# A change to a kernel

A Trainium2 kernel in raw Bass. Each change is traced through the code before it is run; then its result is given, and at the end why.

## The inputs

From the reference program:

~~~python
kernel_name = 'mk_decoder_preln_d2_seqx_r8_2e7b72'
~~~

The reference program's inputs, by name, type and shape:

~~~text
x: float32 [128, 64, 128]
ctx_1024: float32 [128, 64, 128]
mask_BxSxS2_ff0: float32 [128, 64, 64]
L0_attn_Wq: float32 [128, 1024]
L0_attn_Wkv: float32 [128, 128]
L0_attn_Wout: float32 [1024, 128]
L0_attn_bout: float32 [128]
L0_attn_rel_emb: float32 [32, 16]
L0_xattn_Wq: float32 [128, 128]
L0_xattn_bq: float32 [128]
L0_xattn_Wk: float32 [128, 128]
L0_xattn_bk: float32 [128]
L0_xattn_Wv: float32 [128, 128]
L0_xattn_bv: float32 [128]
L0_xattn_Wo: float32 [128, 128]
L0_xattn_bo: float32 [128]
L0_ffn_clip_x: float32 [1]
L0_ffn_clip_down: float32 [1]
L0_ffn_w_gate: float32 [352, 128]
L0_ffn_w_up: float32 [352, 128]
L0_ffn_w_down: float32 [128, 352]
L1_attn_norm1_w: float32 [128]
L1_attn_norm2_w: float32 [128]
L1_attn_g_wq: float32 [128, 128]
L1_attn_g_kv_down: float32 [128, 32]
L1_attn_g_k_up: float32 [32, 32]
L1_attn_g_v_up: float32 [32, 32]
L1_attn_g_wo: float32 [128, 128]
L1_attn_l_wq: float32 [128, 128]
L1_attn_l_wk: float32 [128, 32]
L1_attn_l_wv: float32 [128, 32]
L1_attn_l_wo: float32 [128, 128]
L1_xattn_Wq: float32 [128, 1024]
L1_xattn_bq: float32 [1024]
L1_xattn_Wk: float32 [128, 1024]
L1_xattn_bk: float32 [1024]
L1_xattn_Wv: float32 [128, 1024]
L1_xattn_bv: float32 [1024]
L1_xattn_Wo: float32 [1024, 128]
L1_xattn_bo: float32 [128]
L1_ffn_weight: float32 [128, 128]
L1_ffn_aux_weight1: float32 [128, 128]
L1_ffn_aux_weight2: float32 [128, 128]
L1_ffn_bias: float32 [128]
~~~

## The kernel

This version passes the check below. Parts that the changes do not touch are left out, as marked.

~~~python
from contextlib import ExitStack
import numpy as np
import concourse.bass as bass
from concourse import mybir
F32 = mybir.dt.float32
BF16 = mybir.dt.bfloat16
ALU = mybir.AluOpType
ACT = mybir.ActivationFunctionType
AX = mybir.AxisListType
P = 128
D = 128
S = 64
HEADS = 16
DH = 64
HD = 8
KVG = 4
WINDOW = 32
FF = 352
FCH = [(0, 128), (128, 128), (256, 96)]
GROUP = 4
QMAX = 127.0
MAGIC = 12582912.0
# ... lines 23 to 28 stand in the diff
    def put(name, a):
        nonlocal at
        full = np.zeros((P, a.shape[1]), np.float32)
        full[:a.shape[0]] = a
        CONSTS[name] = (at, a.shape[0], a.shape[1])
        cols.append(full)
        at += a.shape[1]
    put("ident", np.eye(P, dtype=np.float32))
    tok = np.arange(P) % S
    j = np.arange(S)
    put("causal_add", np.where(j[None, :] > tok[:, None], np.float32(NEG), np.float32(0)))
    n = np.maximum(np.arange(2 * S - 1) - (S - 1), 0)
    nf = np.maximum(n, 1).astype(np.float32)
# ... lines 42 to 50 stand in the diff
        inv = (np.float32(1.0) / np.float32(base) ** (np.arange(0, HD, 2, dtype=np.float32) / np.float32(HD))).astype(np.float32)
        freq = tok.astype(np.float32)[:, None] * inv[None, :]
        cos = np.repeat(np.cos(freq).astype(np.float32), 2, axis=1)
        sin = np.repeat(np.sin(freq).astype(np.float32), 2, axis=1)
        sin[:, 0::2] *= -1
        put(name, np.concatenate([cos, sin], axis=1))
    return np.concatenate(cols, axis=1)
constants()
CW = sum(w for _, _, w in CONSTS.values())
def after(eng, sem, t, back=0, per=1):
    if isinstance(t, int) and t - back < 0:
        return
    eng.wait_ge(sem, (t - back + 1) * per)
# ... lines 64 to 69 left out
def skewed(eng, n, pieces, unroll=2):
    deepest = max(lag for lag, _ in pieces)
    start = min(-(-(deepest + 4) // unroll) * unroll, n)
    def step(u, parity):
        for lag, piece in pieces:
            t = u - lag
            if not isinstance(t, int) or 0 <= t < n:
                piece(t, (parity - lag) % unroll)
    for u in range(start):
        step(u, u % unroll)
    if start < n:
        with eng.Fori(start // unroll, n // unroll) as i:
            for m in range(unroll):
                step(i * unroll + m, m)
    for u in range(n, n + deepest):
        step(u, u % unroll)
def tile_of(tensor, t):
    return tensor[:, t * D:(t + 1) * D] if isinstance(t, int) else tensor[:, bass.ds(t * D, D)]
def bcast(ap, pos, n):
    v = ap.unsqueeze(pos)
    shape = list(v.shape)
    shape[pos] = n
    return v.to_broadcast(shape)
def const(k, name):
    at, rows, width = CONSTS[name]
    return k["constant"][0:rows, at:at + width]
# ... lines 96 to 138 left out
def setup(k, res):
# ... lines 140 to 142 left out
    k["X"] = sb("x", [P, k["NT"] * D])
    k["H"] = sb("h", [P, k["NT"] * D])
    k["ones"] = sb("ones", [P, P])
# ... lines 146 to 152 left out
    k["a_bias"] = sb("a_bias", [P, 8, S])
# ... lines 154 to 173 left out
    with ExitStack() as ctx:
# ... lines 175 to 200 left out
        ident = const(k, "ident")
# ... lines 202 to 249 left out
        with nc.Block() as block:
            @block.sync
            def _(sp):
# ... lines 253 to 255 left out
                for c0 in range(0, k["NT"], 8):
                    n = min(8, k["NT"] - c0)
# ... lines 258 to 260 left out
                sp.wait_ge(x_loaded, 16 * -(-k["NT"] // 8))
# ... lines 262 to 267 left out
            def _(pool):
                pool.memset(k["ones"][:, :], 1.0).then_inc(cleared, 1)
# ... lines 270 to 277 left out
            def _(pe):
                pe.wait_ge(first_loaded, 32)
                toe = const(k, "toeplitz")
                for half in range(2):
                    for jj in range(S):
                        bank = pc if jj < 32 else pd
                        last = pe.matmul(bank[half * 64:half * 64 + 64, (jj % 32) * 16:(jj % 32) * 16 + 16],
                                         toe[:, S - 1 - jj:2 * S - 1 - jj], rel[:, :], start=True, stop=True)
# ... lines 286 to 288 left out
                for n, name in enumerate(("cwq", "cwk", "cwv", "cwo")):
                    pe.transpose(pa[:, n * D:(n + 1) * D], sq[name][:, :], ident)
                pe.transpose(pb[:, 0:D], sq["lw"][:, :], ident)
                pe.transpose(pb[0:32, D:2 * D], kvd[:, :], ident).then_inc(tposed, 1)
# ... lines 293 to 296 left out
                pe.matmul(pe_[:, 0:D], k["ones"][0:1, :], rows[0:1, 0, :], start=True, stop=True)
                pe.matmul(pe_[:, D:2 * D], k["ones"][0:1, :], rows[0:1, 1, :], start=True, stop=False)
                pe.matmul(pe_[:, D:2 * D], cbvB[:, :], k["c_wo"][:, :], start=False, stop=True)
                pe.matmul(pe_[:, 2 * D:3 * D], k["ones"][0:1, :], rows[0:1, 2, :], start=True, stop=False)
# ... lines 301 to 306 left out
                for n in range(6):
                    fn = FCH[n % 3][1]
                    bank = pf if n < 3 else pg
                    pe.transpose(bank[:, (n % 3) * D:(n % 3) * D + fn], fq[0:fn, n, 0:D], ident[0:fn, 0:fn])
                for c, (f0, fn) in enumerate(FCH):
                    pe.transpose(ph[0:fn, c * D:(c + 1) * D], fq[:, 6, f0:f0 + fn], ident)
                pe.matmul(ph[:, 3 * D:4 * D], k["ones"][:, :], fdiag[:, :], start=True, stop=True).then_inc(fT, 1)
            @block.vector
            def _(dve):
                dve.wait_ge(first_loaded, 32)
                dve.wait_ge(biasp, 1)
                causal = const(k, "causal_add")
                for half in range(2):
                    r = slice(half * 64, half * 64 + 64)
                    for n, bank in enumerate((pc, pd)):
                        src = bank[r, :].rearrange("p (j h e) -> p h j e", h=8, e=2)[:, :, :, half]
                        dve.scalar_tensor_tensor(out=k["a_bias"][r, :, n * 32:n * 32 + 32], in0=src, scalar=float(DH) ** 0.5,
                                                 in1=bcast(causal[r, n * 32:n * 32 + 32], 1, 8),
                                                 op0=ALU.mult, op1=ALU.add)
# ... lines 326 to 335 left out
                dve.tensor_scalar(cbvB[:, :], k["ones"][:, :], cbv[:, 0:1], None, ALU.mult).then_inc(bcol, 1)
                dve.tensor_tensor(xbvB[:, :, :], bcast(k["ones"][:, :], 1, 8), bcast(xbv[:, :], 2, P), ALU.mult).then_inc(bcol, 1)
# ... lines 338 to 348 left out
                link(dve.tensor_scalar(fscale[:, :], fmax[:, :], 1.0 / QMAX, None, ALU.mult))
                link(dve.reciprocal(finv[:, :], fscale[:, :]))
                for n, fn, w in parts:
                    ins = dve.tensor_scalar(fq[0:fn, n, 0:w], fw[0:fn, n, 0:w], finv[0:fn, n:n + 1], QMAX, ALU.mult, ALU.min)
# ... lines 353 to 361 left out
                dve.tensor_scalar(fdiag[:, :], ident, fscale[:, 6:7], None, ALU.mult).then_inc(fd, 1)
                dve.wait_ge(lat, 1)
                dve.tensor_scalar(k["s_w"][0][:, 0:D], raw_s[0][:, 0:D], nw[:, 0:1], None, ALU.mult)
                dve.tensor_scalar(k["s_w"][0][:, D:D + 64], pb[:, 256:320], nw[:, 0:1], None, ALU.mult)
                dve.tensor_scalar(k["s_w"][1][:, :], raw_s[1][:, :], nw[:, 1:2], None, ALU.mult)
# ... lines 367 to 395 left out
def norm_apply(norm, dve, src, t, s):
    after(dve, norm["rstd_done"], t)
    after(dve, norm["xT_psum"], t, 2)
    dve.tensor_scalar(norm["xn"][:, s, :], src, norm["mv"][:, s, 0:1], norm["rstd"][:, s:s + 1],
                      ALU.subtract, ALU.mult).then_inc(norm["xn_done"], 1)
def wide_attention(k, cross):
    nc, NT, X = k["nc"], k["NT"], k["X"]
    ident = const(k, "ident")
# ... lines 404 to 407 left out
    with ExitStack() as ctx:
# ... lines 409 to 413 left out
        sc = sb("sc", [P, 2, 2, 8, S])
# ... lines 415 to 418 left out
        oT = sb("oT", [P, 2, 8, 2, S])
# ... lines 420 to 431 left out
        zeroed = sem("zeroed")
        q_psum, q_done, k_done, v_psum, v_done = sem("q_psum"), sem("q"), sem("k"), sem("v_psum"), sem("v")
        s_psum, biased, max_done, shifted = sem("scores_psum"), sem("scores"), sem("row_max"), sem("shifted")
        exp_done, sum_done, inv_done, prob_done = sem("exp"), sem("row_sum"), sem("inverse"), sem("probs")
        p_psum, p_done, o_psum, o_done = sem("probsT_psum"), sem("probsT"), sem("outT_psum"), sem("outT")
        y_psum, xb_done, x_done = sem("y_psum"), sem("x_plus_bias"), sem("x")
        with nc.Block() as block:
            if cross:
                @block.sync
                def _(sp):
# ... lines 442 to 446 left out
                    skewed(sp, NT, [(0, load)])
            @block.tensor
            def _(pe):
                def turn(t, s):
# ... lines 451 to 457 left out
                    pe.transpose(misc[:, 0:P], norm["xn"][:, s, :], ident).then_inc(norm["xT_psum"], 1)
                    if cross:
                        pe.transpose(misc[:, P:2 * P], cx[:, s, :], ident).then_inc(cT_psum, 1)
# ... lines 461 to 483 left out
                def values(t, s):
# ... lines 485 to 488 left out
                def scores(t, s):
                    after(pe, q_done, t, per=4)
                    after(pe, k_done, t, per=8 if cross else 1)
                    for b in range(2):
                        for ch in range(8):
                            for half in range(2):
                                r = slice(half * 64, half * 64 + 64)
                                last = pe.matmul(qs[b][r, ch * S:(ch + 1) * S], qz[:, s, ch, b, r],
                                                 kT[:, s, ch if cross else 0, b * S:(b + 1) * S], start=True, stop=True)
                        last.then_inc(s_psum, 1)
                def turn_probs(t, s):
                    after(pe, prob_done, t)
                    if cross:
                        pe.wait_ge(k_done, 8 * (min(t + 2, NT) if isinstance(t, int) else t + 2))
                    for b in range(2):
                        after(pe, p_done, t, 1, per=2)
                        for q in range(4):
                            last = pe.transpose(pp[b][:, q * P:(q + 1) * P],
                                                sc[:, s, b, 2 * q:2 * q + 2, :].rearrange("p a b -> p (a b)"), ident)
                        last.then_inc(p_psum, 1)
                def attend(t, s):
                    if cross:
                        pe.wait_ge(v_done, 8 * (min(t + 2, NT) if isinstance(t, int) else t + 2))
                    else:
                        after(pe, v_done, t, per=4)
                    for b in range(2):
                        after(pe, o_done, t, 1, per=2)
                        pe.wait_ge(p_done, t * 2 + b + 1)
                        if cross:
                            for n in range(8):
                                for e in range(2):
                                    last = pe.matmul(oo[b][e * 64:e * 64 + 64, n * S:(n + 1) * S], vz[:, s, b, n, e, :],
                                                     pt[:, s, b, n * S:(n + 1) * S], start=True, stop=True)
# ... lines 522 to 525 left out
                def output(t, s):
# ... lines 527 to 531 left out
                    last.then_inc(y_psum, 1)
                pe.wait_ge(zeroed, 2)
                if cross:
                    skewed(pe, NT, [(4, turn_probs), (2, project_queries), (4, attend), (2, project_keys), (4, output),
                                    (2, values), (2, scores), (1, turn)])
                else:
                    skewed(pe, NT, [(4, turn_probs), (2, project_queries), (2, project_key_value), (4, attend),
                                    (2, scores), (4, output), (1, turn)])
            @block.scalar
            def _(act):
# ... lines 542 to 561 left out
                def values(t, s):
# ... lines 563 to 577 left out
                def turned(t, s):
# ... lines 579 to 585 left out
                def exponent(t, s):
# ... lines 587 to 593 left out
                def outT(t, s):
                    after(act, y_psum, t, 2)
                    for b in range(2):
                        act.wait_ge(o_psum, t * 2 + b + 1)
                        act.activation(oT[:, s, :, b, :], oo[b][:, :].rearrange("p (n i) -> p n i", i=S), ACT.Copy).then_inc(o_done, 1)
                if cross:
                    skewed(act, NT, [(4, probsT), (3, exponent), (4, outT), (2, keys), (2, values), (1, turned)])
                else:
                    skewed(act, NT, [(4, probsT), (2, queries), (2, key), (3, exponent), (4, outT), (2, values), (1, turned)])
            @block.vector
            def _(dve):
# ... lines 605 to 608 left out
                def queries(t, s):
                    after(dve, s_psum, t, 2, per=2)
                    for b in range(2):
                        dve.wait_ge(q_psum, t * 2 + b + 1)
                        for half in range(2):
                            r = slice(half * 64, half * 64 + 64)
                            for seq in range(2):
                                last = dve.tensor_tensor(qz[r, s, 4 * b:4 * b + 4, seq, half * 64:half * 64 + 64],
                                                         qs[b][r, :].rearrange("p (c q i) -> p c q i", c=4, q=2)[:, :, seq, :],
                                                         bcast(k["x_bq"][r, 4 * b:4 * b + 4], 2, S), ALU.add)
                            last.then_inc(q_done, 1)
                def softmax(t, s):
                    for b in range(2):
                        dve.wait_ge(s_psum, t * 2 + b + 1)
                        psum = qs[b][:, :].rearrange("p (c j) -> p c j", j=S)
                        m = mx[:, s, 8 * b:8 * b + 8]
                        if cross:
# ... lines 626 to 628 left out
                            dve.tensor_tensor(sc[:, s, b, :, :], psum, bcast(m, 2, S), ALU.subtract).then_inc(shifted, 1)
                        else:
                            after(dve, p_psum, t, 2, per=2)
                            dve.scalar_tensor_tensor(out=sc[:, s, b, :, :], in0=psum, scalar=scale, in1=k["a_bias"][:, :, :],
                                                     op0=ALU.mult, op1=ALU.add).then_inc(biased, 1)
# ... lines 634 to 636 left out
                            dve.tensor_tensor(sc[:, s, b, :, :], sc[:, s, b, :, :], bcast(m, 2, S), ALU.subtract).then_inc(shifted, 1)
# ... lines 638 to 643 left out
                def residual(t, s):
                    after(dve, y_psum, t)
# ... lines 646 to 650 left out
                dve.memset(qz[:, :, :, :, :], 0.0).then_inc(zeroed, 1)
                dve.memset(vz[:, :, :, :, :, :], 0.0).then_inc(zeroed, 1)
                if cross:
                    skewed(dve, NT, [(3, softmax), (2, queries), (3, sums), (0, measure), (1, apply), (3, copy_x), (4, residual)])
                else:
                    skewed(dve, NT, [(5, residual), (0, measure), (1, apply), (4, copy_x), (3, sums), (2, softmax)])
            @block.gpsimd
            def _(pool):
                def rsqrt(t, s):
                    norm_rsqrt(k, norm, pool, t, s)
                def normalise(t, s):
                    after(pool, inv_done, t)
                    v = sc[:, s, :, :, :].rearrange("p b c j -> p (b c) j")
                    pool.tensor_tensor(v, v, bcast(rs[:, s, :], 2, S), ALU.mult).then_inc(prob_done, 1)
                skewed(pool, NT, [(0, rsqrt), (3, normalise)])
def narrow_cross_attention(k):
    nc, NT, X = k["nc"], k["NT"], k["X"]
    ident = const(k, "ident")
    heads = const(k, "head_of_row")
    scale = float(HD) ** -0.5
    VW = HD + 1
    with ExitStack() as ctx:
# ... lines 673 to 676 left out
        mask = sb("mask", [P, 2, S])
        qz = sb("qz", [P, 2, 2, P])
        kt = sb("kt", [P, 2, 2, S])
        kz = sb("kz", [P, 2, 2, 8, S])
        vz = sb("vz", [P, 2, 8, 2, 2, VW])
        sc = sb("sc", [P, 2, HEADS, S])
# ... lines 683 to 694 left out
        zeroed, one = sem("zeroed"), sem("ones")
        cT_psum, cT_done, q_psum, q_done, k_done, kz_done = (sem("cT_psum"), sem("cT"), sem("qk_psum"), sem("q"),
                                                             sem("k"), sem("k_blocks"))
        v_psum, v_done, s_psum, biased, max_done, shifted = (sem("v_psum"), sem("v"), sem("scores_psum"), sem("scores"),
                                                             sem("row_max"), sem("shifted"))
        exp_done, p_psum, p_done, a_psum, inv_done, o_done = (sem("exp"), sem("probsT_psum"), sem("probsT"),
                                                              sem("av_psum"), sem("inverse"), sem("out"))
        oT_psum, oT_done, y_psum, xb_done, x_done = (sem("outT_psum"), sem("outT"), sem("y_psum"),
                                                     sem("x_plus_bias"), sem("x"))
        with nc.Block() as block:
            @block.sync
            def _(sp):
                def load(t, s):
# ... lines 708 to 711 left out
                    sp.dma_start(mask[:, s, :], k["dram"]["mask"][at, :]).then_inc(mask_in[s], 16)
                skewed(sp, NT, [(0, load)])
            @block.tensor
            def _(pe):
                def turn(t, s):
# ... lines 717 to 720 left out
                    pe.transpose(misc[:, 0:P], norm["xn"][:, s, :], ident).then_inc(norm["xT_psum"], 1)
                    pe.transpose(misc[:, P:2 * P], cx[:, s, :], ident).then_inc(cT_psum, 1)
                def project(t, s):
# ... lines 724 to 734 left out
                def project_values(t, s):
                    pe.wait_ge(cT_done, min(t + 2, NT) if isinstance(t, int) else t + 2)
                    after(pe, v_done, t, 1, per=4)
                    pe.matmul(misc[:, 2 * P:3 * P], cT[:, s, :], k["c_wv"][:, :], start=True, stop=True).then_inc(v_psum, 1)
                def scores(t, s):
                    after(pe, q_done, t, per=4)
                    for g in range(2):
                        pe.wait_ge(kz_done, t * 2 + g + 1)
                        after(pe, biased, t, 1, per=2)
                        pe.matmul(ss[g][:, :], qz[:, s, g, :], kz[:, s, g, :, :].rearrange("p h j -> p (h j)"),
                                  start=True, stop=True).then_inc(s_psum, 1)
                def turn_probs(t, s):
                    after(pe, exp_done, t)
                    for b in range(2):
                        after(pe, p_done, t, 1, per=2)
                        for n in range(4):
                            h = 8 * b + 2 * n
                            last = pe.transpose(pp[b][:, n * P:(n + 1) * P],
                                                sc[:, s, h:h + 2, :].rearrange("p a b -> p (a b)"), ident)
                        last.then_inc(p_psum, 1)
                def attend(t, s):
# ... lines 756 to 764 left out
                def turn_out(t, s):
                    after(pe, o_done, t)
                    after(pe, x_done, t, 1)
                    pe.transpose(yy[:, 0:P], o[:, s, :, :].rearrange("p h d -> p (h d)"), ident).then_inc(oT_psum, 1)
                def output(t, s):
                    after(pe, oT_done, t)
                    pe.matmul(yy[:, P:2 * P], oT[:, s, :], k["c_wo"][:, :], start=True, stop=True).then_inc(y_psum, 1)
                pe.wait_ge(zeroed, 3)
                pe.wait_ge(one, 2)
                skewed(pe, NT, [(6, turn_out), (5, turn_probs), (6, output), (2, project), (3, project_values), (5, attend),
                                (3, scores), (1, turn)])
            @block.scalar
            def _(act):
                def turned(t, s):
# ... lines 779 to 782 left out
                def values(t, s):
# ... lines 784 to 790 left out
                def exponent(t, s):
# ... lines 792 to 798 left out
                def outT(t, s):
                    after(act, oT_psum, t)
                    act.activation(oT[:, s, :], yy[:, 0:P], ACT.Copy).then_inc(oT_done, 1)
                def queries_keys(t, s):
# ... lines 803 to 810 left out
                    for b in range(2):
                        r = slice(b * 64, b * 64 + 64)
                        for g in range(2):
                            act.activation(qz[r, s, g, b * S:b * S + S], v[r, 0, g, b, :], ACT.Identity, bias=k["c_bq"][r, g:g + 1]).then_inc(q_done, 1)
                act.wait_ge(zeroed, 3)
                act.wait_ge(one, 2)
                skewed(act, NT, [(6, outT), (5, probsT), (2, queries_keys), (3, values), (4, exponent), (1, turned)])
            @block.vector
            def _(dve):
# ... lines 820 to 823 left out
                def softmax(t, s):
                    landed(dve, mask_in, t, s)
                    after(dve, p_psum, t, 2, per=2)
                    for g in range(2):
                        dve.wait_ge(s_psum, t * 2 + g + 1)
                        dve.scalar_tensor_tensor(out=sc[:, s, 8 * g:8 * g + 8, :], in0=ss[g][:, :].rearrange("p (h j) -> p h j", j=S),
                                                 scalar=scale, in1=bcast(mask[:, s, :], 1, 8),
                                                 op0=ALU.mult, op1=ALU.add).then_inc(biased, 1)
# ... lines 832 to 834 left out
                    dve.tensor_tensor(sc[:, s, :, :], sc[:, s, :, :], bcast(mx[:, s, :], 2, S), ALU.subtract).then_inc(shifted, 1)
                def normalise(t, s):
# ... lines 837 to 841 left out
                    dve.tensor_tensor(o[:, s, :, :], v[:, :, 0:HD], bcast(rs[:, s, :], 2, HD), ALU.mult).then_inc(o_done, 1)
                def residual(t, s):
                    after(dve, y_psum, t)
# ... lines 845 to 848 left out
                dve.memset(qz[:, :, :, :], 0.0).then_inc(zeroed, 1)
                dve.memset(vz[:, :, :, :, :, :], 0.0).then_inc(zeroed, 1)
                dve.memset(kz[:, :, :, :, :], 0.0).then_inc(zeroed, 1)
                dve.wait_ge(zeroed, 3)
# ... lines 853 to 855 left out
                skewed(dve, NT, [(4, softmax), (6, residual), (0, measure), (1, apply), (5, copy_x), (5, normalise)])
            @block.gpsimd
            def _(pool):
                def rsqrt(t, s):
                    norm_rsqrt(k, norm, pool, t, s)
                def blocks(t, s):
                    after(pool, k_done, t, per=4)
                    after(pool, s_psum, t, 2, per=2)
                    for g in range(2):
                        pool.tensor_tensor(kz[:, s, g, :, :], bcast(kt[:, s, g, :], 1, 8), bcast(heads, 2, S), ALU.mult).then_inc(kz_done, 1)
                pool.wait_ge(zeroed, 3)
                skewed(pool, NT, [(0, rsqrt), (2, blocks)])
def ffn(k):
    nc, NT, X, H = k["nc"], k["NT"], k["X"], k["H"]
    ident = const(k, "ident")
    NG = NT // GROUP
    GW = GROUP * P
    with ExitStack() as ctx:
        sb, ps, sem = allocator(nc, ctx, "ff")
        HT = sb("hidden", [P, 3, NT * P])
# ... lines 876 to 889 left out
        def scale_steps(dve, n, top_ready):
# ... lines 891 to 895 left out
            dve.scalar_tensor_tensor(out=sact[:, n:n + 1], in0=sig[:, n:n + 1], scalar=1.0 / QMAX, in1=alltop[:, n:n + 1],
                                     op0=ALU.mult, op1=ALU.mult).then_inc(scales[n], 1)
# ... lines 898 to 900 left out
        with nc.Block() as block:
            @block.scalar
            def _(act):
                act.activation(sig[:, :], k["f_clip"][:, :], ACT.Exp, scale=-1.0).then_inc(e_done, 1)
                act.activation(identb[:, :], ident, ACT.Copy)
            @block.vector
            def _(dve):
# ... lines 908 to 916 left out
                def apply(g, s):
                    after(dve, rstd_done, g)
                    for n in range(GROUP):
                        t = g * GROUP + n
                        dve.tensor_scalar(tile_of(H, t), tile_of(X, t), mv[:, s, n, 0:1], rstd[:, s, n:n + 1],
                                          ALU.subtract, ALU.mult).then_inc(normed, 1)
                dve.memset(amax[:, :], 0.0).then_inc(cleared, 1)
                skewed(dve, NG, [(2, apply), (0, statistics), (0, mean_variance)])
                dve.wait_ge(normed, NT)
# ... lines 926 to 929 left out
                dve.tensor_scalar(sgate[:, :], k["f_sg"][:, :], sact[:, 0:1], None, ALU.mult)
                dve.tensor_scalar(sup[:, :], k["f_su"][:, :], sact[:, 0:1], None, ALU.mult)
            @block.gpsimd
            def _(pool):
                def rsqrt(g, s):
                    after(pool, mv_done, g, per=GROUP)
                    pool.tensor_tensor(ve[:, s, :], mv[:, s, :, 1], bcast(k["eps_ln"][:, 0], 1, GROUP), ALU.add).then_inc(ve_done, 1)
# ... lines 937 to 939 left out
                skewed(pool, NG, [(0, rsqrt)])
                pool.wait_ge(top_done, 1)
                pool.partition_all_reduce(alltop[:, 0:1], top[:, 0:1], P, bass.bass_isa.ReduceOp.max).then_inc(all_done, 1)
        with ExitStack() as c2:
# ... lines 944 to 952 left out
            g_psum, u_psum, s_done, h_done = sem2("gate_psum"), sem2("up_psum"), sem2("silu"), sem2("hidden")
# ... lines 954 to 956 left out
            with nc.Block() as block:
                @block.vector
                def _(dve):
                    def clip_high(g, s):
                        dve.tensor_scalar(xr[:, s, :], group_of(H, g), sinv[:, 0:1], QMAX, ALU.mult, ALU.min).then_inc(r1, 1)
# ... lines 962 to 968 left out
                    def hidden(c):
                        f0, fn = FCH[c]
                        def piece(g, s):
# ... lines 972 to 974 left out
                            dve.scalar_tensor_tensor(out=HT[0:fn, c, cols], in0=up[c][0:fn, :], scalar=sup[0:fn, c:c + 1],
                                                     in1=sil[0:fn, c, :], op0=ALU.mult, op1=ALU.mult).then_inc(h_done, 1)
                        return piece
                    skewed(dve, NG, [(3, hidden(0)), (0, clip_high), (3, hidden(1)), (0, clip_low), (3, hidden(2)), (0, integers)])
# ... lines 979 to 986 left out
                    dve.tensor_scalar(sdown[:, :], k["f_sd"][:, :], sact[:, 1:2], None, ALU.mult)
# ... lines 988 to 992 left out
                def _(pe):
                    def turn(g, s):
# ... lines 995 to 1006 left out
                    skewed(pe, NG, [(1, turn), (2, products)])
                @block.scalar
                def _(act):
                    def turned(g, s):
# ... lines 1011 to 1018 left out
                    skewed(act, NG, [(1, turned), (2, silu)])
        with ExitStack() as c3:
# ... lines 1021 to 1025 left out
            r1, r2, q_done, y_psum, scaled, x_done = sem3("clip_high"), sem3("rounded"), sem3("quantised"), sem3("y_psum"), sem3("scaled"), sem3("x")
            with nc.Block() as block:
                @block.vector
                def _(dve):
                    def clip_high(g, s):
                        cols = slice(g * GW, (g + 1) * GW) if isinstance(g, int) else bass.ds(g * GW, GW)
                        after(dve, q_done, g, 2, per=3)
                        for c, (f0, fn) in enumerate(FCH):
                            dve.tensor_scalar(hr[0:fn, s, c, :], HT[0:fn, c, cols], sinv[0:fn, 1:2], QMAX, ALU.mult, ALU.min).then_inc(r1, 1)
# ... lines 1035 to 1038 left out
                    def scale_down(g, s):
                        after(dve, y_psum, g)
                        dve.tensor_tensor(yt[:, s, :].rearrange("p (n c) -> p n c", n=GROUP),
                                          yp[s][:, :].rearrange("p (n c) -> p n c", n=GROUP), bcast(sdown[:, :], 1, GROUP),
                                          ALU.mult).then_inc(scaled, 1)
                    def residual_x(g, s):
                        after(dve, scaled, g)
                        dve.tensor_tensor(group_of(X, g), group_of(X, g), yt[:, s, :], ALU.add).then_inc(x_done, 1)
                    skewed(dve, NG, [(0, clip_high), (3, scale_down), (0, clip_low), (3, residual_x)])
                @block.scalar
                def _(act):
                    def integers(g, s):
                        after(act, r2, g, per=3)
                        after(act, y_psum, g, 2)
                        for c, (f0, fn) in enumerate(FCH):
                            act.activation(hq[0:fn, s, c, :], hr[0:fn, s, c, :], ACT.Copy, bias=-MAGIC).then_inc(q_done, 1)
                    skewed(act, NG, [(1, integers)])
                @block.tensor
                def _(pe):
                    def down(g, s):
                        after(pe, q_done, g, per=3)
                        after(pe, scaled, g, 2)
                        for n in range(GROUP):
                            for c, (f0, fn) in enumerate(FCH):
                                last = pe.matmul(yp[s][:, n * P:(n + 1) * P], hq[0:fn, s, c, n * P:(n + 1) * P],
                                                 k["f_wd"][0:fn, c, :], start=(c == 0), stop=(c == 2))
                        last.then_inc(y_psum, 1)
                    skewed(pe, NG, [(2, down)])
def narrow_self_attention(k, local):
# ... lines 1068 to 1074 stand in the diff
    NQK = HEADS + KVG
    with ExitStack() as ctx:
        sb, ps, sem = allocator(nc, ctx, "lo" if local else "gl")
        stats, mv = sb("stats", [P, 2, 6]), sb("mv", [P, 2, 2])
        ve, rstd = sb("ve", [P, 2]), sb("rstd", [P, 2])
        rstats, rmv = sb("rstats", [P, 2, 6]), sb("rmv", [P, 2, 2])
        ms, rms = sb("ms", [P, 2]), sb("rms", [P, 2])
        hn = sb("hn", [P, 2, D])
        hT = sb("hT", [P, 2, P])
        rc, rsn = sb("rc", [P, 2, NQK, HD]), sb("rsn", [P, 2, NQK, HD])
        rot, sq = sb("rot", [P, 2, NQK, HD]), sb("sq", [P, 2, NQK, HD])
        qk_ms, qk_r = sb("qk_ms", [P, 2, NQK]), sb("qk_r", [P, 2, NQK])
        qn = sb("qn", [P, 2, 4, 4, HD])
        kn = sb("kn", [P, 2, KVG, HD])
        qT = sb("qT", [P, 2, 2, 4, S])
        kz = sb("kz", [P, 2, 2, KVG, S])
        vz = sb("vz", [P, 4, 2, 2, 2, VW])
        pr = sb("pr", [P, 2, 8, 2, S])
        rs = sb("rs", [P, 2, HEADS])
        o = sb("o", [P, 2, HEADS, HD])
        oT = sb("oT", [P, 2, P])
        hsum = sb("hsum", [P, 2, D])
        misc, qkv, tq, tk, av, yy = ps("misc"), ps("qkv"), ps("tq"), ps("tk"), ps("av"), ps("yy")
# ... lines 1098 to 1105 stand in the diff
            if not local:
                @block.sync
                def _(sp):
                    load_late_weights(k, sp, late_loaded)
            @block.tensor
            def _(pe):
                def turn(t, four):
                    s = four % 2
                    after(pe, sg["normed"], t)
                    after(pe, sg["hT"], t, 1)
                    pe.transpose(misc[:, 0:P], hn[:, s, :], ident).then_inc(sg["hT_psum"], 1)
                def project(t, four):
# ... lines 1118 to 1123 left out
                def turn_queries_keys(t, four):
                    s = four % 2
                    after(pe, sg["qkn"], t, per=2)
                    after(pe, sg["qT"], t, 1)
                    after(pe, sg["k_blocks"], t, 1, per=KVG)
                    for r in range(4):
                        pe.transpose(tq[0:32, r * P:(r + 1) * P], qn[:, s, r, :, :].rearrange("p g d -> p (g d)"), ident)
                    pe.transpose(tk[0:32, 0:P], kn[:, s, :, :].rearrange("p g d -> p (g d)"), ident).then_inc(sg["qkT_psum"], 1)
                def scores(t, four):
                    s = four % 2
                    after(pe, sg["qT"], t)
                    after(pe, sg["k_blocks"], t, per=KVG)
                    for b in range(2):
                        after(pe, sg["exp"], t, 1, per=2)
                        for g in range(2):
                            last = pe.matmul(ss[b][:, g * 256:(g + 1) * 256],
                                             kz[:, s, b, 2 * g:2 * g + 2, :].rearrange("p g j -> p (g j)"),
                                             qT[:, s, b, :, :].rearrange("p r i -> p (r i)"), start=True, stop=True)
# ... lines 1142 to 1148 stand in the diff
                        for b in range(2):
                            last = pe.matmul(av[b * 64:b * 64 + 64, n * 2 * VW:(n + 1) * 2 * VW], pr[:, s, n, b, :],
                                             vz[:, four, n // 4, b, :, :].rearrange("p e d -> p (e d)"), start=True, stop=True)
                    last.then_inc(sg["av_psum"], 1)
                def turn_out(t, four):
                    s = four % 2
                    after(pe, sg["out"], t)
                    after(pe, sg["hsum"], t, 1)
                    pe.transpose(yy[:, 0:P], o[:, s, :, :].rearrange("p h d -> p (h d)"), ident).then_inc(sg["outT_psum"], 1)
                def output(t, four):
# ... lines 1159 to 1167 stand in the diff
                    s = four % 2
                    after(act, sg["hT_psum"], t)
                    after(act, sg["qkv_psum"], t, 2)
                    act.activation(hT[:, s, :], misc[:, 0:P], ACT.Copy).then_inc(sg["hT"], 1)
                def values(t, four):
                    s = four % 2
                    after(act, sg["sin"], t, per=2)
                    after(act, sg["av_psum"], t, 4)
                    for b in range(2):
                        for e in range(2):
                            act.activation(vz[e * 64:e * 64 + 64, four, :, b, e, 0:HD],
                                           qkv[b * 64:b * 64 + 64, D + 32:D + 64].rearrange("p (n e d) -> p n e d", n=2, e=2)[:, :, e, :],
                                           ACT.Copy).then_inc(sg["v"], 1)
                def queriesT(t, four):
                    s = four % 2
                    after(act, sg["qkT_psum"], t)
                    after(act, sg["scores_psum"], t, 2, per=2)
                    act.activation(qT[0:32, s, :, :, :].rearrange("p b r i -> p r b i"),
                                   tq[0:32, :].rearrange("p (r b i) -> p r b i", r=4, b=2), ACT.Copy).then_inc(sg["qT"], 1)
                def key_blocks(t, four):
                    s = four % 2
                    after(act, sg["qkT_psum"], t)
                    after(act, sg["scores_psum"], t, 2, per=2)
                    for g in range(KVG):
                        act.activation(kz[0:32, s, :, g, :], tk[0:32, 0:P].rearrange("p (b j) -> p b j", b=2), ACT.Copy,
                                       scale=groups[0:32, g:g + 1]).then_inc(sg["k_blocks"], 1)
                def exponent(t, four):
                    s = four % 2
                    after(act, sg["av_psum"], t, 2)
                    for b in range(2):
                        act.wait_ge(sg["scores_psum"], t * 2 + b + 1)
                        act.activation(pr[:, s, :, b, :], ss[b][:, :].rearrange("p (n i) -> p n i", i=S), ACT.Exp,
                                       scale=HD * float(HD) ** -0.5).then_inc(sg["exp"], 1)
                def outT(t, four):
                    s = four % 2
# ... lines 1203 to 1209 stand in the diff
                    s = four % 2
                    dve.bn_stats(stats[:, s, :], tile_of(X, t)).then_inc(sg["stats"], 1)
                def hidden_mean(t, four):
                    s = four % 2
                    after(dve, sg["stats"], t)
                    after(dve, sg["rstd"], t, 2)
                    gate(k, dve)
                    dve.bn_aggr(mv[:, s, :], stats[:, s, :]).then_inc(sg["mean_var"], 1)
                def normed_hidden(t, four):
                    s = four % 2
                    after(dve, sg["rstd"], t)
                    dve.tensor_scalar(tile_of(H, t), tile_of(X, t), mv[:, s, 0:1], rstd[:, s:s + 1],
                                      ALU.subtract, ALU.mult).then_inc(sg["hidden"], 1)
                def rms_measure(t, four):
                    s = four % 2
                    if not local:
                        after(dve, sg["hidden"], t)
                        gate(k, dve)
                    dve.bn_stats(rstats[:, s, :], tile_of(H, t)).then_inc(sg["rms_stats"], 1)
                def rms_mean(t, four):
# ... lines 1230 to 1233 left out
                def rms_square(t, four):
# ... lines 1235 to 1237 left out
                    dve.scalar_tensor_tensor(out=ms[:, s:s + 1], in0=rmv[:, s, 0:1], scalar=rmv[:, s, 0:1], in1=rmv[:, s, 1:2],
                                             op0=ALU.mult, op1=ALU.add).then_inc(sg["mean_square"], 1)
                def rms_apply(t, four):
# ... lines 1241 to 1243 left out
                    dve.tensor_scalar(hn[:, s, :], tile_of(H, t), rms[:, s:s + 1], None, ALU.mult).then_inc(sg["normed"], 1)
                def rotate(t, four):
                    s = four % 2
                    after(dve, sg["qkv_psum"], t)
                    qk = qkv[:, 0:NQK * HD].rearrange("p (h d) -> p h d", d=HD)
                    pairs = qkv[:, 0:NQK * HD].rearrange("p (h i two) -> p h i two", i=4, two=2)
                    dve.tensor_tensor(rc[:, s, :, :], qk, bcast(rope[:, 0:HD], 1, NQK), ALU.mult).then_inc(sg["cos"], 1)
                    sn = rsn[:, s, :, :].rearrange("p h (i two) -> p h i two", two=2)
                    sin = rope[:, HD:2 * HD].rearrange("p (i two) -> p i two", two=2)
                    for n in range(2):
                        dve.tensor_tensor(sn[:, :, :, n], pairs[:, :, :, 1 - n], bcast(sin[:, :, n], 1, NQK), ALU.mult).then_inc(sg["sin"], 1)
                def rotate_sum(t, four):
                    s = four % 2
# ... lines 1257 to 1267 stand in the diff
                    dve.tensor_tensor(sq[:, s, :, :], rot[:, s, :, :], rot[:, s, :, :], ALU.mult).then_inc(sg["squared"], 1)
                def qk_sum(t, four):
                    s = four % 2
                    after(dve, sg["squared"], t)
                    after(dve, sg["qk_r"], t, 2)
                    dve.tensor_reduce(qk_ms[:, s, :], sq[:, s, :, :], AX.X, ALU.add).then_inc(sg["qk_ms"], 1)
                def qk_apply(t, four):
                    s = four % 2
                    after(dve, sg["qk_r"], t)
                    after(dve, sg["qkT_psum"], t, 2)
                    q = rot[:, s, 0:HEADS, :].rearrange("p (g r) d -> p r g d", g=KVG)
                    r = qk_r[:, s, 0:HEADS].rearrange("p (g r) -> p r g", g=KVG)
                    dve.tensor_tensor(qn[:, s, :, :, :], q, bcast(r, 3, HD), ALU.mult).then_inc(sg["qkn"], 1)
                    dve.tensor_tensor(kn[:, s, :, :], rot[:, s, HEADS:NQK, :], bcast(qk_r[:, s, HEADS:NQK], 2, HD), ALU.mult).then_inc(sg["qkn"], 1)
                def invert_sums(t, four):
                    s = four % 2
                    after(dve, sg["av_psum"], t)
                    v = av[:, 0:HEADS * VW].rearrange("p (h d) -> p h d", d=VW)
                    dve.reciprocal(rs[:, s, :], v[:, :, HD]).then_inc(sg["inverse"], 1)
                def divide(t, four):
                    s = four % 2
                    v = av[:, 0:HEADS * VW].rearrange("p (h d) -> p h d", d=VW)
                    after(dve, sg["inverse"], t)
                    after(dve, sg["outT_psum"], t, 2)
                    dve.tensor_tensor(o[:, s, :, :], v[:, :, 0:HD], bcast(rs[:, s, :], 2, HD), ALU.mult).then_inc(sg["out"], 1)
                def residual(t, four):
                    s = four % 2
                    after(dve, sg["y_psum"], t)
                    if not local:
                        dve.tensor_tensor(tile_of(H, t), yy[:, P:2 * P], tile_of(H, t), ALU.add).then_inc(sg["hsum"], 1)
                    else:
                        dve.tensor_tensor(hsum[:, s, :], yy[:, P:2 * P], tile_of(H, t), ALU.add).then_inc(sg["hsum"], 1)
                def residual_x(t, four):
                    s = four % 2
                    if local:
                        after(dve, sg["hsum"], t)
                        dve.tensor_tensor(tile_of(X, t), hsum[:, s, :], tile_of(X, t), ALU.add).then_inc(sg["x"], 1)
                dve.memset(vz[:, :, :, :, :, :], 0.0).then_inc(sg["zeroed"], 1)
# ... lines 1306 to 1320 stand in the diff
                def rsqrt(t, four):
                    s = four % 2
                    after(pool, sg["mean_var"], t)
                    pool.tensor_tensor(ve[:, s:s + 1], mv[:, s, 1:2], k["eps_ln"][:, :], ALU.add).then_inc(sg["var_eps"], 1)
                    after(pool, sg["var_eps"], t)
                    after(pool, sg["hidden"], t, 2)
                    pool.tensor_tensor(rstd[:, s:s + 1], ve[:, s:s + 1], k["neg_half"][:, 0:1], ALU.pow).then_inc(sg["rstd"], 1)
                def rms_rsqrt(t, four):
                    s = four % 2
                    after(pool, sg["mean_square"], t)
                    pool.tensor_tensor(ms[:, s:s + 1], ms[:, s:s + 1], k["eps_rms"][:, :], ALU.add).then_inc(sg["rms_ve"], 1)
                    after(pool, sg["rms_ve"], t)
                    after(pool, sg["normed"], t, 2)
                    pool.tensor_tensor(rms[:, s:s + 1], ms[:, s:s + 1], k["neg_half"][:, 0:1], ALU.pow).then_inc(sg["rms"], 1)
                def qk_rsqrt(t, four):
# ... lines 1336 to 1339 left out
                    after(pool, sg["qkn"], t, 2, per=2)
                    pool.tensor_tensor(qk_r[:, s, :], qk_ms[:, s, :], k["neg_half"][:, 0:NQK], ALU.pow).then_inc(sg["qk_r"], 1)
                shift = 0 if local else 2
                front = [] if local else [(0, rsqrt)]
                skewed(pool, NT, front + [(shift, rms_rsqrt), (2 + shift, qk_rsqrt)], 4)
def last_layer(k):
    nc, NT, X = k["nc"], k["NT"], k["X"]
    NG, GW = NT // GROUP, GROUP * P
    ident = const(k, "ident")
    with ExitStack() as ctx:
# ... lines 1350 to 1360 left out
        xT_psum, xT_done, y_psum, tanh_done, back_psum = sem("xT_psum"), sem("xT"), sem("y_psum"), sem("tanh"), sem("back_psum")
        out_done, stored = sem("out"), [sem(f"stored{s}") for s in range(2)]
        with nc.Block() as block:
            @block.tensor
            def _(pe):
                def turn(g, s):
                    after(pe, normed, g, per=GROUP)
                    after(pe, xT_done, g, 2)
                    for n in range(GROUP):
                        last = pe.transpose(turned_ps[s][:, n * P:(n + 1) * P], xn[:, s, n, :], ident)
                    last.then_inc(xT_psum, 1)
                def product(g, s):
                    after(pe, xT_done, g)
                    after(pe, tanh_done, g, 2)
                    pe.matmul(product_ps[s][:, :], k["l_w"][:, :], xT[:, s, :], start=True, stop=True).then_inc(y_psum, 1)
                def turn_back(g, s):
                    after(pe, tanh_done, g)
                    after(pe, out_done, g, 2)
                    for n in range(GROUP):
                        last = pe.transpose(back_ps[s][:, n * P:(n + 1) * P], th[:, s, n * P:(n + 1) * P], ident)
                    last.then_inc(back_psum, 1)
                skewed(pe, NG, [(1, turn), (2, product), (3, turn_back)])
            @block.scalar
            def _(act):
                def turned(g, s):
                    after(act, xT_psum, g)
                    after(act, y_psum, g, 2)
                    act.activation(xT[:, s, :], turned_ps[s][:, :], ACT.Copy).then_inc(xT_done, 1)
                def tanh(g, s):
                    after(act, y_psum, g)
                    after(act, back_psum, g, 2)
                    act.activation(th[:, s, :], product_ps[s][:, :], ACT.Tanh, bias=k["l_bias"][:, 0:1]).then_inc(tanh_done, 1)
                skewed(act, NG, [(1, turned), (2, tanh)])
            @block.vector
            def _(dve):
# ... lines 1396 to 1404 left out
                def apply(g, s):
                    after(dve, rstd_done, g)
                    after(dve, xT_psum, g, 2)
                    for n in range(GROUP):
                        dve.tensor_scalar(xn[:, s, n, :], tile_of(X, g * GROUP + n), mv[:, s, n, 0:1], rstd[:, s, n:n + 1],
                                          ALU.subtract, ALU.mult).then_inc(normed, 1)
                def residual(g, s):
# ... lines 1412 to 1415 left out
                skewed(dve, NG, [(1, apply), (0, statistics), (4, residual), (0, mean_variance)])
            @block.gpsimd
            def _(pool):
                def rsqrt(g, s):
                    after(pool, mv_done, g, per=GROUP)
                    pool.tensor_tensor(ve[:, s, :], mv[:, s, :, 1], bcast(k["eps_ln"][:, 0], 1, GROUP), ALU.add).then_inc(ve_done, 1)
# ... lines 1422 to 1424 left out
                skewed(pool, NG, [(0, rsqrt)])
            @block.sync
            def _(sp):
# ... lines 1428 to 1432 left out
                skewed(sp, NG, [(0, store)])
# ... lines 1434 to 1441 left out
def build(nc, dram, tiles, stop=99):
    k = {"nc": nc, "dram": dram, "NT": tiles}
# ... lines 1444 to 1456 left out
def kernel(**inputs):
# ... lines 1458 to 1461 left out
    for name, a in list(inputs.items()) + [("constants", constants())]:
        a = np.ascontiguousarray(a)
# ... lines 1464 to 1466 left out
        dram["mask" if name.startswith("mask") else name] = nc.dram_tensor(
# ... lines 1468 to 1470 left out
    dram["out"] = nc.dram_tensor("out_dram", (tokens, D), F32, kind="ExternalOutput").ap()
# ... lines 1472 to 1474 left out
~~~

## The check

Each version is built for the chip and then run in the instruction-level simulator with its race detector on. The run must end, and the outputs must be finite and agree with the reference within bounds. A version can fail by a data race, a semaphore race, a deadlock, NaN or inf, wrong values, a read of memory that it has not written, or a refusal by the build. The simulator fills memory that was never written with NaN and refuses most reads of bytes that still belong to an earlier tile.

## Change 1, to the kernel above

~~~diff
--- before.py
+++ after.py
@@ -23,6 +23,7 @@
 EPS_LN = 1e-5
 EPS_RMS = 1e-6
 NEG = -3.0e38
+DROPPED = -1.0e30
 CONSTS = {}
 def constants():
     cols, at = [], 0
@@ -42,9 +43,9 @@
     large = 16 + (np.log(nf / np.float32(16)) / np.float32(np.log(128 / 16)) * 16).astype(np.int32)
     bucket = np.where(n < 16, n, np.minimum(large, 31))
     put("toeplitz", (np.arange(32)[:, None] == bucket[None, :]).astype(np.float32))
-    dist = j[None, :] - tok[:, None]
-    put("keep_global", (dist >= 0).astype(np.float32))
-    put("keep_local", ((dist >= 0) & (dist < WINDOW)).astype(np.float32))
+    dist = np.arange(-S, S)[:, None] - j[None, :]
+    for name, drop in (("mask_global", dist < 0), ("mask_local", (dist < 0) | (dist >= WINDOW))):
+        put(name, np.where(drop & (np.arange(P)[:, None] >= S), np.float32(DROPPED), np.float32(0)))
     put("head_of_row", ((np.arange(P) // HD % 8)[:, None] == np.arange(8)[None, :]).astype(np.float32))
     put("group_of_row", ((np.arange(32) // HD)[:, None] == np.arange(4)[None, :]).astype(np.float32))
     for name, base in (("rope_global", 1000000.0), ("rope_local", 10000.0)):
@@ -1068,7 +1069,7 @@
     nc, NT, X, H = k["nc"], k["NT"], k["X"], k["H"]
     ident = const(k, "ident")
     groups = const(k, "group_of_row")
-    keep = const(k, "keep_local" if local else "keep_global")
+    mask = const(k, "mask_local" if local else "mask_global")
     rope = const(k, "rope_local" if local else "rope_global")
     w, wo = k["s_w"][local], k["s_wo"][local]
     VW = HD + 1
@@ -1098,8 +1099,8 @@
         ss = [ps("ss0"), ps("ss1")]
         names = ("stats", "mean_var", "var_eps", "rstd", "hidden", "rms_stats", "rms_mean_var", "mean_square", "rms_ve",
                  "rms", "normed", "hT_psum", "hT", "qkv_psum", "cos", "sin", "rotated", "squared", "qk_ms", "qk_mse", "qk_r",
-                 "qkn", "v", "qkT_psum", "qT", "k_blocks", "scores_psum", "exp", "probs", "av_psum", "inverse", "out",
-                 "outT_psum", "outT", "y_psum", "hsum", "x", "zeroed", "ones")
+                 "qkn", "v", "qkT_psum", "qT", "k_blocks", "scores_psum", "exp", "av_psum", "inverse", "out",
+                 "outT_psum", "outT", "y_psum", "hsum", "x", "zeroed", "masked", "ones")
         sg = {n: sem(n) for n in names}
         late_loaded = sem("late_weights")
         with nc.Block() as block:
@@ -1142,7 +1143,7 @@
                         last.then_inc(sg["scores_psum"], 1)
                 def attend(t, four):
                     s = four % 2
-                    after(pe, sg["probs"], t)
+                    after(pe, sg["exp"], t, per=2)
                     after(pe, sg["v"], t, per=4)
                     after(pe, sg["out"], t, 1)
                     for n in range(8):
@@ -1159,9 +1160,9 @@
                     s = four % 2
                     after(pe, sg["outT"], t)
                     pe.matmul(yy[:, P:2 * P], oT[:, s, :], wo[:, :], start=True, stop=True).then_inc(sg["y_psum"], 1)
-                pe.wait_ge(sg["zeroed"], 3)
+                pe.wait_ge(sg["masked"], 8)
                 pe.wait_ge(sg["ones"], 2)
-                skewed(pe, NT, [(4, turn_queries_keys), (7, turn_out), (6, attend), (7, output), (2, project), (4, scores), (1, turn)], 4)
+                skewed(pe, NT, [(4, turn_queries_keys), (6, turn_out), (5, attend), (6, output), (2, project), (4, scores), (1, turn)], 4)
             @block.scalar
             def _(act):
                 def turned(t, four):
@@ -1203,7 +1204,7 @@
                     after(act, sg["outT_psum"], t)
                     act.activation(oT[:, s, :], yy[:, 0:P], ACT.Copy).then_inc(sg["outT"], 1)
                 act.wait_ge(sg["ones"], 2)
-                skewed(act, NT, [(4, queriesT), (7, outT), (4, key_blocks), (4, exponent), (2, values), (1, turned)], 4)
+                skewed(act, NT, [(4, queriesT), (6, outT), (4, key_blocks), (4, exponent), (2, values), (1, turned)], 4)
             @block.vector
             def _(dve):
                 def hidden(t, four):
@@ -1257,11 +1258,6 @@
                     after(dve, sg["sin"], t, per=2)
                     after(dve, sg["squared"], t, 2)
                     dve.tensor_tensor(rot[:, s, :, :], rc[:, s, :, :], rsn[:, s, :, :], ALU.add).then_inc(sg["rotated"], 1)
-                def drop(t, four):
-                    s = four % 2
-                    after(dve, sg["exp"], t, per=2)
-                    v = pr[:, s, :, :, :].rearrange("p n b i -> p (n b) i")
-                    dve.tensor_tensor(v, v, bcast(keep, 1, 16), ALU.mult).then_inc(sg["probs"], 1)
                 def qk_measure(t, four):
                     s = four % 2
                     after(dve, sg["rotated"], t)
@@ -1306,15 +1302,19 @@
                 dve.memset(qT[:, :, :, :, :], 0.0).then_inc(sg["zeroed"], 1)
                 dve.memset(kz[:, :, :, :, :], 0.0).then_inc(sg["zeroed"], 1)
                 dve.wait_ge(sg["zeroed"], 3)
+                for n in range(2):
+                    for b in range(2):
+                        dve.tensor_copy(qT[64:P, n, b, :, :], bcast(ident[64:P, 64:P], 1, 4)).then_inc(sg["masked"], 1)
+                        dve.tensor_copy(kz[64:P, n, b, :, :], bcast(mask[64:P, :], 1, KVG)).then_inc(sg["masked"], 1)
                 for e in range(2):
                     dve.memset(vz[e * 64:e * 64 + 64, :, :, :, e, HD].rearrange("p s n b -> p (s n) b"), 1.0).then_inc(sg["ones"], 1)
                 if local:
-                    skewed(dve, NT, [(4, qk_apply), (8, residual), (5, drop), (8, residual_x), (0, rms_measure), (6, invert_sums),
-                                     (0, rms_mean), (6, divide), (2, rotate), (0, rms_square), (2, rotate_sum),
+                    skewed(dve, NT, [(4, qk_apply), (7, residual), (0, rms_measure), (7, residual_x), (0, rms_mean), (5, invert_sums),
+                                     (5, divide), (2, rotate), (0, rms_square), (2, rotate_sum),
                                      (1, rms_apply), (2, qk_measure), (2, qk_sum)], 4)
                 else:
-                    skewed(dve, NT, [(6, qk_apply), (10, residual), (7, drop), (0, hidden), (8, invert_sums), (1, normed_hidden),
-                                     (8, divide), (0, hidden_mean), (4, rotate), (2, rms_measure), (4, rotate_sum), (2, rms_mean),
+                    skewed(dve, NT, [(6, qk_apply), (9, residual), (0, hidden), (1, normed_hidden), (7, invert_sums),
+                                     (7, divide), (0, hidden_mean), (4, rotate), (2, rms_measure), (4, rotate_sum), (2, rms_mean),
                                      (4, qk_measure), (3, rms_apply), (2, rms_square), (4, qk_sum)], 4)
             @block.gpsimd
             def _(pool):
~~~

### Trace

1. Hunks in order.
 - New float constant `DROPPED`.
 - `constants()`: `keep_global`/`keep_local` become `mask_global`/`mask_local`, built on `dist = np.arange(-S, S)[:, None] - j[None, :]`.
 - Head of `narrow_self_attention`: `keep` becomes `mask`.
 - Semaphore names: "probs" out, "masked" in.
 - `attend` waits on `sg["exp"]` per=2.
 - PE start waits `masked` 8 in place of `zeroed` 3. PE lags: turn_out 7→6, attend 6→5, output 7→6.
 - ACT lag: outT 7→6.
 - DVE piece `drop` is removed.
 - DVE preamble: eight `tensor_copy` into rows 64..127 of `qT` and `kz`. Both DVE lists get new lags and a new order.

2. Constants. `dist` has shape (128, 64), as the old one did, so each `put` takes 64 columns and later offsets do not move. For row p ≥ 64, with q = p−64, the value is −1e30 where q−j < 0 (or ≥ 32 for local) and 0 elsewhere. Rows below 64 are 0 by the `>= S` term. `tok` is still used by the rope lines. The new columns sit where the old ones did in the constant tensor, which `setup` loads before this block.

3. Is the mask the right way round? The score is `pe.matmul(ss[b][:, g*256...], kz[:, s, b, 2g:2g+2, :], qT[:, s, b, :, :])`. The Trainium skill's TensorE page gives `lhsT.T @ rhs`, so out[(g j),(r i)] = Σ_p kz[p,g,j]·qT[p,r,i]. Rows 64..127 contribute Σ_q mask[64+q,j]·ident[64+q,64+i] = mask[64+i, j]: query i, key j, dropped when i < j. The old `keep` had the key on the partition and kept query−key ≥ 0 (in [0, 32) for local). The two agree. For local, at i=40, j=8 the distance is 32, dropped in both; at j=9 it is 31, kept in both. Every query keeps j=i, so no sum is zero.

4. Could −1e30 make NaN or inf? The products are −1e30·1 or ±0, and the sum is about −1e30. `exponent` scales by 8·8^−0.5 ≈ 2.83, giving −2.83e30, inside fp32 range. exp of that is 0, the value the multiplication by `keep` used to leave. Kept entries gain only zeros. Finite.

5. Shapes and legality of the copies. `qT[64:P, n, b, :, :]` is [64,4,64], and `bcast(ident[64:P, 64:P], 1, 4)` is [64,4,64]. `kz[64:P, n, b, :, :]` is [64,4,64], and `bcast(mask[64:P, :], 1, KVG)` is the same. All operands lie in SBUF on partitions 64..127, with one tensor input each, so the two-input quadrant hang on the VectorE page does not arise from them. Both slots n and both b are filled: 2·2·2 = 8 increments, matching `pe.wait_ge(sg["masked"], 8)`.

6. Who else writes those bytes? The memsets of `vz`, `qT`, `kz` cover every row and are followed by `dve.wait_ge(sg["zeroed"], 3)`, so the copies come after them. ACT writes only `qT[0:32, ...]` and `kz[0:32, ...]`, and only after `ones` ≥ 2, issued behind that wait. Rows 32..63 stay zero. Slot reuse on ACT never touches rows 64 up, so the mask lasts for all tiles. PE no longer waits on `zeroed`, but `masked` 8 comes from instructions issued after that wait, so the memsets are ordered too. `vz` is also covered by `ones` 2 and `v`.

7. `attend` and `pr`. `exponent` posts two `exp` per tile. `after(pe, sg["exp"], t, per=2)` waits 2 at t=0, 4 at t=1, 2t+2 generally: both halves. Reuse: `exponent` waits `av_psum` t−2, so slot s is rewritten only after attend t−2 has read it. With `drop` gone, nobody else touches `pr`. Its only waits were on `exp`; the only printed wait on "probs" was the one replaced. No printed line still names `keep`.

8. Deadlock on the new lags, local case, step u.
 - PE: turn_queries_keys(u−4), turn_out(u−6), attend(u−5), output(u−6), project(u−2), scores(u−4), turn(u−1).
 - DVE: qk_apply(u−4), residual(u−7), rms_measure(u), residual_x(u−7), rms_mean(u), invert_sums(u−5), divide(u−5), rotate(u−2), and the rest.
 - ACT: queriesT, outT(u−6), key_blocks, exponent(u−4), values, turned.

 At u=10: turn_queries_keys(6) needs qk_apply(6), first on DVE, which needs qk_r 6 from pool step 8. turn_out(4) needs `out` 4 (DVE step 9) and `hsum` 3, which is residual(3), second on DVE at step 10; that needs output(3), PE step 9. attend(5) needs exp 5 (ACT step 9) and out 4 (DVE step 9). output(4) needs outT(4), second on ACT behind queriesT(6), both fed by the first two PE pieces. invert_sums(5) and divide(5) need attend(5), PE's third piece. rotate(8) needs project(8), fifth on PE, whose hT comes from ACT step 9; project's remaining waits are left out. scores(6) needs queriesT/key_blocks(6) and exp 5; exponent(6) needs scores(6) and av_psum 4. values(8) needs rotate(8) and av_psum 4. No arrow points back.

9. Global case. The DVE lags less 2 are qk_apply 4, residual 7, invert_sums 5, divide 5, rotate 2: the relations of step 8. The front: hidden(u), then normed_hidden(u−1), needs rstd(u−1) from pool step u−1. Pool's rsqrt(u−1) needs mean_var(u−1) from DVE step u−1. rms_measure(u−2) waits `hidden`, written by normed_hidden at step u−1. rms_apply(u−3) needs rms_rsqrt(u−3), pool step u−1, fed by rms_square(u−3) at DVE step u−1. No cycle. `gate` is left out; its calls are kept.

10. Loop ends. PE: deepest 6, start = 12 as before (7 gave 12). DVE local: 7 gives 12. DVE global: 9 gives 16, as 10 did. In the loop the smallest t is 12−6 = 6 on PE, 5 on DVE local, 7 on DVE global, so no wait value goes negative. The tail runs n..n+deepest−1, enough for each list's last tile.

11. PSUM banks, which the PSUM page says collide without arbitration. `av`: attend(t) waits `out` t−1, posted by divide after `inverse`, so both DVE reads are done. `yy`: turn_out(t) waits `hsum` t−1, which follows output(t−1) and therefore outT(t−1); output(t) waits `outT` t. `ss`: scores waits both `exp` of t−1. `vz` has four slots and values waits `av_psum` t−4. The lag changes alter none of these waits.

12. New DVE neighbours. invert_sums and divide are adjacent now, but divide waits `inverse` t. residual and residual_x have rms_measure between them, and residual_x waits `hsum` t. hidden(u) and normed_hidden(u−1) use opposite slots. rms_measure and rms_mean now have residual_x between them; the opening lines of rms_mean are left out and are not altered.

13. Weighing: mask orientation, ordering, counts and lags all close. The riskiest new access is the PE read of rows 64..127 of `qT` and `kz`, closed by `pe.wait_ge(sg["masked"], 8)` behind `dve.wait_ge(sg["zeroed"], 3)`. The forecast is a pass, with the remaining doubt in the lines left out.

Verdict before the run: it passes the check (chance of passing: 92 in 100).

### Result

The version passed the check.

## Why change 1 passed

A near version produced NaN or inf:

~~~text
NonfiniteError: dt.float32@gl_ss0_set:[[512, 128], [1, 512]]_scaled_and_biased has 32256 nonfinite elements, 49.21875%
~~~

From that version to this one:

~~~diff
--- before.py
+++ after.py
@@ -24,4 +24,5 @@
 EPS_RMS = 1e-6
 NEG = -3.0e38
+DROPPED = -1.0e30
 CONSTS = {}
 def constants():
@@ -45,5 +46,5 @@
     dist = np.arange(-S, S)[:, None] - j[None, :]
     for name, drop in (("mask_global", dist < 0), ("mask_local", (dist < 0) | (dist >= WINDOW))):
-        put(name, np.where(drop & (np.arange(P)[:, None] >= S), np.float32(NEG), np.float32(0)))
+        put(name, np.where(drop & (np.arange(P)[:, None] >= S), np.float32(DROPPED), np.float32(0)))
     put("head_of_row", ((np.arange(P) // HD % 8)[:, None] == np.arange(8)[None, :]).astype(np.float32))
     put("group_of_row", ((np.arange(32) // HD)[:, None] == np.arange(4)[None, :]).astype(np.float32))
~~~

The delicate point is the size of the additive mask. The drop now happens inside `scores`: rows 64 to 127 of `kz` hold `mask` and those of `qT` hold `ident`, so a dropped score leaves the matmul at about the mask value. `exponent` then multiplies by `scale=HD * float(HD) ** -0.5`, which is about 2.83, before the exponential.

With `NEG = -3.0e38` the scaled value is about -8.5e38, past the fp32 limit of about 3.4e38, so it becomes -inf. The near version's message names `gl_ss0` and `scaled_and_biased`: exactly this step. Its count fits. One 64 by 64 block drops 64·63/2 = 2016 pairs, and one `ss` bank holds 2·2·4 = 16 blocks, giving 32256 of 65536, or 49.21875%.

`DROPPED = -1.0e30` keeps the scaled value near -2.83e30, finite, and its exponential is 0. The deciding rule is fp32 range, from the code, with the checker's refusal of nonfinite intermediates, from the message. The Trainium skill's page on activation LUTs gives `exp` of -Inf as 0, measured, so the near version might still compute correctly on a chip; not run.

The trace in hindsight. The forecast was right. Step 4 decided it: it multiplied -1e30 by about 2.83 and found -2.83e30 inside fp32 range. The final step, however, named the `masked` wait as the riskiest point, while the near run shows the mask's magnitude was the edge. Step 3's orientation and step 8's lag trace are consistent with the pass. Steps 8, 9 and 12 rested partly on left-out lines, among them the rest of `project`'s waits and the start of `rms_mean`; the pass settles those doubts for the simulator only.

To carry over. When a multiplicative mask becomes an additive one placed ahead of a scaled exponential, multiply the mask constant by that scale and check that the product stays within fp32 range, since the simulator refuses a nonfinite scaled input.
